# Pre-filled first blocks and rearranged padding of the expert row lists, with earlier b1 loads, later table waits on PE, and part of the low-half cut moved to VectorE

A Trainium2 kernel in raw Bass, reviewed for correctness before it was run.

## The reference

~~~python
import numpy as np
import jax
import jax.numpy as jnp
def _softmax(x, axis=-1):
    return jax.nn.softmax(x, axis=axis)
def _gelu(x):
    return jax.nn.gelu(x, approximate=True)
def _silu(x):
    return jax.nn.silu(x)
def _sigmoid(x):
    return jax.nn.sigmoid(x)
def _layernorm(x, axis=-1, eps=1e-05):
    m = jnp.mean(x, axis=axis, keepdims=True)
    v = jnp.var(x, axis=axis, keepdims=True)
    return (x - m) / jnp.sqrt(v + eps)
def _scatter_add(tgt, idx, src, axis=0):
    return tgt.at[idx].add(src)
def _segment_sum(src, seg, n):
    return jax.ops.segment_sum(src, seg, n)
kernel_name = 'mk_adj_ffn_d1_adj_r2_8df035'
def setup_inputs(seed: int=0):
    np.random.seed(seed)
    _w = jnp.asarray
    def _rec_inputs():
        import jax
        import jax.numpy as jnp
        _gk = jax.random.key(seed)
        x = 4.136e-05 + 0.9999 * jax.random.normal(jax.random.fold_in(_gk, 1), (4096, 256), jnp.float32)
        _a = jax.random.bernoulli(jax.random.fold_in(_gk, 2), 0.000488281, (4096, 4096))
        _a = jnp.logical_or(_a, jnp.swapaxes(_a, -1, -2))
        _a = jnp.logical_or(_a, jnp.eye(4096, dtype=bool))
        _af = _a.astype(jnp.float32)
        adj = _af
        return (x, adj)
    x, adj = _rec_inputs()
    def _L0_gnn_setup():
        import jax, jax.numpy as jnp
        import numpy as np
        N = 8192
        D_IN = 256
        D_OUT = 256
        AVG_DEG = 32.0
        key = jax.random.key(seed)
        k1, k2, k3, k4 = jax.random.split(key, 4)
        p = AVG_DEG / N
        adjacency = (jax.random.uniform(k1, (N, N)) < p).astype(jnp.float32)
        adjacency = jnp.maximum(adjacency, adjacency.T)
        node_degree = jnp.sum(adjacency, axis=1, keepdims=True) + 1.0
        x = jax.random.normal(k2, (N, D_IN), dtype=jnp.float32)
        W = jax.random.normal(k3, (D_IN, D_OUT), dtype=jnp.float32) * (1.0 / np.sqrt(D_IN))
        b = jax.random.normal(k4, (D_OUT,), dtype=jnp.float32) * 0.01
        return {'x': x, 'adjacency': adjacency, 'node_degree': node_degree, 'W': W, 'b': b}
    _L0_gnn_all = _L0_gnn_setup()
    _L0_gnn_in = {k: v for k, v in _L0_gnn_all.items() if k in ('W', 'b')}
    del _L0_gnn_all
    def _L0_ffn_setup():
        import jax, jax.numpy as jnp
        import numpy as np
        IN_DIM = 256
        HID = 512
        E = 16
        TOPK = 2
        key = jax.random.key(seed)
        ks = jax.random.split(key, 8)
        s = 0.02
        x = jax.random.normal(ks[0], (4, 1024, IN_DIM), dtype=jnp.float32)
        Wr = jax.random.normal(ks[1], (IN_DIM, E), dtype=jnp.float32) * s
        br = jnp.zeros((E,), dtype=jnp.float32)
        W1 = jax.random.normal(ks[2], (E, IN_DIM, HID), dtype=jnp.float32) * s
        b1 = jnp.zeros((E, HID), dtype=jnp.float32)
        W2 = jax.random.normal(ks[3], (E, HID, IN_DIM), dtype=jnp.float32) * s
        b2 = jnp.zeros((E, IN_DIM), dtype=jnp.float32)
        return {'x': x, 'Wr': Wr, 'br': br, 'W1': W1, 'b1': b1, 'W2': W2, 'b2': b2}
    _L0_ffn_all = _L0_ffn_setup()
    _L0_ffn_in = {k: v for k, v in _L0_ffn_all.items() if k in ('Wr', 'br', 'W1', 'b1', 'W2', 'b2')}
    del _L0_ffn_all
    return {'x': x, 'adj': adj, 'L0_gnn_W': _L0_gnn_in['W'], 'L0_gnn_b': _L0_gnn_in['b'], 'L0_ffn_Wr': _L0_ffn_in['Wr'], 'L0_ffn_br': _L0_ffn_in['br'], 'L0_ffn_W1': _L0_ffn_in['W1'], 'L0_ffn_b1': _L0_ffn_in['b1'], 'L0_ffn_W2': _L0_ffn_in['W2'], 'L0_ffn_b2': _L0_ffn_in['b2']}
def reference(x, adj, L0_gnn_W, L0_gnn_b, L0_ffn_Wr, L0_ffn_br, L0_ffn_W1, L0_ffn_b1, L0_ffn_W2, L0_ffn_b2):
    import jax
    import jax.numpy as jnp
    def _L0_gnn_ref(x, adjacency, node_degree, W, b):
        import jax, jax.numpy as jnp
        import numpy as np
        N = 8192
        D_IN = 256
        D_OUT = 256
        AVG_DEG = 32.0
        n = adjacency.shape[0]
        a_hat = adjacency + jnp.eye(n, dtype=adjacency.dtype)
        dinv = jax.lax.rsqrt(node_degree)
        a_norm = dinv * a_hat * dinv
        pooled = a_norm @ x + x
        return jax.nn.relu(pooled @ W + b)
    def _L0_ffn_ref(x, Wr, br, W1, b1, W2, b2):
        import jax, jax.numpy as jnp
        import numpy as np
        IN_DIM = 256
        HID = 512
        E = 16
        TOPK = 2
        token_shape = x.shape[:-1]
        xf = x.reshape(-1, x.shape[-1])
        T = xf.shape[0]
        logits = xf @ Wr + br
        probs = jax.nn.softmax(logits, axis=-1)
        topk_w, topk_idx = jax.lax.top_k(probs, TOPK)
        topk_w = topk_w / jnp.maximum(topk_w.sum(-1, keepdims=True), 1e-09)
        combine = jnp.zeros((T, E), dtype=xf.dtype).at[jnp.arange(T)[:, None], topk_idx].add(topk_w)
        y = jnp.zeros_like(xf)
        for e in range(E):
            h = jax.nn.gelu(xf @ W1[e] + b1[e], approximate=False)
            o = h @ W2[e] + b2[e]
            y = y + combine[:, e:e + 1] * o
        y = xf + y
        return y.reshape(*token_shape, IN_DIM)
    deg = jnp.maximum((adj != 0).astype(jnp.float32).sum(-1), 1.0)
    x = x + _L0_gnn_ref(_layernorm(x, axis=-1), adj, deg[..., None], L0_gnn_W, L0_gnn_b)
    x = x + _L0_ffn_ref(_layernorm(x, axis=-1)[None], L0_ffn_Wr, L0_ffn_br, L0_ffn_W1, L0_ffn_b1, L0_ffn_W2, L0_ffn_b2)[0]
    return x
_drawn_inputs = setup_inputs
def setup_inputs(seed=0):
    import zlib
    import numpy as np
    out = dict(_drawn_inputs(seed))
    spreads = {'L0_ffn_br': (0.0, 0.287), 'L0_ffn_b1': (0.0, 0.8), 'L0_ffn_b2': (0.0, 0.272)}
    factors = {'L0_gnn_b': 8.0}
    for name, (base, spread) in spreads.items():
        noise = np.random.default_rng([zlib.crc32(name.encode()), seed]).standard_normal(out[name].shape)
        drawn = base * np.exp(spread * noise) if base else spread * noise
        out[name] = jnp.asarray(drawn.astype(out[name].dtype))
    for name, factor in factors.items():
        out[name] = (out[name] * factor).astype(out[name].dtype)
    return out
~~~

## The kernel before

This version passed the check below.

Parts that the change does not touch are left out, as marked.

~~~python
from contextlib import ExitStack
import numpy as np
import concourse.bass as bass
from concourse import mybir
ALU = mybir.AluOpType
ACT = mybir.ActivationFunctionType
AX_X = mybir.AxisListType.X
F32 = mybir.dt.float32
F16 = mybir.dt.float16
I32 = mybir.dt.int32
U32 = mybir.dt.uint32
P = 128
N = 4096
D = 256
E = 16
H = 512
TOPK = 2
T = N // P
DC = D // P
HC = H // P
CH = 4
CW = N // CH
JC = CW // P
AB = 4
DEPTH = 2
LAG = 6
XR = 4
SG = 2.0 ** 8
QUEUE = ((0, 1), (2, 3))
PADS = ((0, 4), (4, 8), (8, 16))
TURN = 2
Q = 4
PQ = P // Q
RUN = 4
WE = 2 * (DC * H + HC * D)
EARLY = E // 2
G = 2 * CH
GRAPH = 4
XC = CH
XT = T // XC
HW = D + 2
EPS = 1e-5
CAP = N
BLOCKS = N * TOPK // P + E - 1
U = 8
ROUNDS = (BLOCKS + U - 1) // U
LATE = 4
ROOM = CAP + P
PLACES = E * ROOM + P
RW = 272
SX = 2.0 ** 11
SY = 2.0 ** 9
SW = 2.0 ** 8
SH = 2.0 ** 6
def build(nc, x, adj, gnn_W, gnn_b, Wr, br, W1, b1, W2, b2, out):
    ctx = ExitStack()
    def sb(name, shape, dt):
        return ctx.enter_context(nc.sbuf_tensor(name, shape, dt))
    def sem(name):
        return ctx.enter_context(nc.semaphore(name))
    rows = nc.dram_tensor("rows", (PLACES, RW), F32, kind="Internal").ap()
# ... lines 62 to 66 left out
    yh, yl = yparts[:, :, 0:HW], yparts[:, :, HW:HW + D]
    def w_at(e, which, part):
        return e * WE + (2 * which + part) * DC * H
    abuf = sb("abuf", [P, AB * Q * CW], F16)
# ... lines 71 to 108 left out
    xf = sb("xf", [P, 2, D], F32)
    xf_twice = [xf[:, k, :].unsqueeze(1).broadcast_to([P, TOPK, D]) for k in range(2)]
    mean = sb("mean", [P, T], F32)
    rstd = sb("rstd", [P, T], F32)
    st6 = sb("st6", [P, XC, XT, 6], F32)
    var8 = sb("var8", [P, XC, XT], F32)
    dif8 = sb("dif8", [P, XT], F32)
    minus = sb("minus", [P, T], F32)
    shift0 = sb("shift0", [P, T], F32)
    pooled = sb("pooled", [P, D], F32)
    x1 = orows[:, 0, :]
    xfT = orows[:, 1, :]
    parts = [feat[:, k, :, 0:D].bitcast(F16).rearrange("p k (v d) -> p v k d", v=2) for k in range(2)]
    rowinfo = feat[:, :, :, D:D + 2]
    pad_at = sb("pad_at", [1, E], I32)
    warm = sb("warm", [P, 1], F32)
    base = [orows[:, 7 - k, :] for k in range(2)]
    deg = sb("deg", [P, 2], F32)
    bst = sb("bst", [P, 6], F32)
    mv = sb("mv", [P, 2], F32)
    vr = sb("vr", [P, 2], F32)
    bs = sb("bs", [P, 2], F32)
    lg = sb("lg", [P, E], F32)
    ex2 = sb("ex2", [P, 1], F32)
    p8 = sb("p8", [P, 8], F32)
    i8 = sb("i8", [P, 8], U32)
    sc = sb("sc", [P, 8], F32)
    i2 = sb("i2", [P, 2], F32)
# ... lines 137 to 153 left out
    banks = [ctx.enter_context(nc.psum_tensor(f"bank{i}", [P, 512], F32)) for i in range(8)]
    ps_P = banks[0]
    ps_X = banks[1]
    ps_acc = banks[2:4]
# ... lines 158 to 161 left out
    q_h = banks[2:4]
    q_g = banks[4:6]
    q_o = banks[6:8]
    S = {}
    def ev(name):
        if name not in S:
            S[name] = sem(name)
        return S[name]
    def after(eng, name, t):
        eng.wait_ge(ev(name), t + 1)
    def passed(eng):
        eng.sem_inc(ev("passed"), 1)
    CONSTANTS = 14
    base_out = [sem(f"base_out{k}") for k in range(2)]
    x_in = [sem(f"x_in{c}") for c in range(XC)]
    a_in = [sem(f"a_in{k}") for k in range(AB)]
    w_in = [sem(f"w_in{k}") for k in range(2)]
    w_late = [sem(f"w_late{k}") for k in range(2)]
    listed = [sem(f"listed{c}") for c in range(2)]
    padded = [sem(f"padded{k}") for k in range(len(PADS))]
    xg_in = [sem(f"xg_in{c}") for c in range(U)]
    added = [sem(f"added{k}") for k in range(2)]
    def after_added(eng, q, r):
        n = q * (U // 2) + r // 2
        eng.wait_ge(added[r % 2], (n + 1) * 16)
# ... lines 187 to 191 left out
    def load_adj(eng, i, k, b):
        eng.dma_start(arrived[b * PQ:(b + 1) * PQ, k % AB, :, :],
                      adj_v[bass.ds(pair(i, k), 1), k % 2, b, :, :, :].rearrange("n i a c -> i (n a) c"))\
           .then_inc(a_in[k % AB], 16)
    def load_x(eng, c, b):
        eng.dma_start(xin[b * PQ:(b + 1) * PQ, c * XT:(c + 1) * XT, :].rearrange("p (n h) d -> p n (h d)", h=2),
                      x_v[b][:, c * XT // 2:(c + 1) * XT // 2, :]).then_inc(x_in[c], 16)
    consts = [(wr[:, :, :], Wr.rearrange("(c p) n -> p c n", p=P)),
              (b2s, b2),
              (gb, gnn_b.rearrange("(a d) -> a d", a=1).broadcast_to([P, D])),
              (brb[:, :], br.rearrange("(a d) -> a d", a=1).broadcast_to([P, E]))]
    def tile(i, k):
# ... lines 204 to 227 left out
    def late(q, r):
        return (U * q + r) // 2 if isinstance(q, int) and r % 2 and U * q + r < 4 * (E - EARLY) else None
    def w_dram(e, which):
        return (W1, W2)[which][bass.ds(e, 1), :, :].rearrange("a (c p) n -> p (a c) n", p=P)
    def staged(slot, which):
        return wst[:, slot, :].rearrange("p (c n) -> p c n", c=(DC, HC)[which])
    def shift(q, r, k):
# ... lines 235 to 237 left out
    def blk(q, r):
        return q * U + r
    def fixed(q):
        return isinstance(q, int) and q == 0
    def is_block(at, q, r):
        return isinstance(at[0], int) and at == (q, r)
    def in_table(q, r):
        return blk(q, r) - U
    def write_pads(eng, which):
        eng.wait_ge(ev("counted_out"), 1)
        for e in range(*PADS[which]):
            at_place = eng.value_load(pad_at[0:1, e:e + 1], min_val=e * ROOM, max_val=e * ROOM + CAP)
            eng.dma_start(rows[bass.ds(at_place, P), :], pad[:, :]).then_inc(padded[which], 16)
    def after_pads(eng, which):
        first, end = PADS[which]
        eng.wait_ge(padded[which], 16 * (end - first))
    block = ctx.enter_context(nc.Block())
    @block.sync
    def _(sp):
        for b in QUEUE[0]:
            load_x(sp, 0, b)
        sp.dma_start(wg_arrival, gnn_W.rearrange("(c p) n -> p c n", p=P)).then_inc(ev("w_gnn_in"), 16)
        for b in QUEUE[0]:
            load_x(sp, 1, b)
        for dst, src in consts:
            sp.dma_start(dst, src).then_inc(ev("consts_in"), 16)
        for c in (2, 3):
            for b in QUEUE[0] + QUEUE[1]:
                load_x(sp, c, b)
        def store_base(i, k):
            after(sp, "base_made", tile(i, k))
            sp.dma_start(out_v[bass.ds(pair(i, k), 1), k % 2, :, :, :].rearrange("n a i d -> (n a) i d"), base[k % 2])\
              .then_inc(base_out[k % 2], 16)
        def load_b1():
            sp.wait_ge(ev("at_made"), T * CH)
            b1_v = b1.rearrange("(c e) h -> c (e h)", c=CH).unsqueeze(1)
            n = E * H // CH
            for c in range(CH):
                sp.dma_start(b1all[:, c * n:(c + 1) * n], b1_v[c].broadcast_to([P, n])).then_inc(ev("b1_in"), 16)
        def step(i, k):
            t = tile(i, k)
            if is_(t, lambda t: 2 <= t < T + 2):
                store_base(i, k - 2)
            if isinstance(t, int) and t == T:
                load_b1()
            if isinstance(t, int) and t == 0:
                sp.wait_ge(ev("b2_cut"), 1)
                after(sp, "b2_zeros", 0)
                sp.dma_start(b2hl[E:2 * E, :], b2l).then_inc(ev("b2_in"), 16)
            if k % 2 == 0 and is_(t, lambda t: t < T):
                which = k // 2
                if is_(i, lambda i: i >= 1):
                    sp.wait_ge(ev("w_cut"), i * 2 + which - 1)
                sp.dma_start(staged(which, which), w_dram(i, which)).then_inc(w_in[which], 16)
        over_tiles(sp, step)
        def load_block(q, r):
            if not isinstance(q, int) or q > 0:
                after_added(sp, q - 1, r)
            if fixed(q):
                row = r * ROOM
            else:
                passed(sp)
                row = sp.value_load(tab[0:1, bass.ds(in_table(q, r), 1)], min_val=0, max_val=PLACES - P)
            sp.dma_start(xg[r], rows[bass.ds(row, P), :]).then_inc(xg_in[r], 16)
        def load_late(j):
            sp.wait_ge(ev("w_cut"), 2 * EARLY + (j - 1 if j >= 2 else 0))
            sp.dma_start(staged(j % 2, j % 2), w_dram(EARLY + j // 2, j % 2)).then_inc(w_late[j % 2], 16)
        AHEAD = 4
        def bstep(q, r):
            if late(q, r) is not None and late(q, r) + 2 < 2 * (E - EARLY):
                load_late(late(q, r) + 2)
            nxt = shift(q, r, AHEAD)
            if is_block(nxt, 0, PADS[1][0]):
                after_pads(sp, 1)
            if is_block(nxt, 1, 0):
                after(sp, "table_made", 0)
                sp.wait_ge(ev("spare_pads"), 16)
                after_pads(sp, 2)
            if exists(*nxt):
                load_block(*nxt)
        load_late(0)
        load_late(1)
        write_pads(sp, 0)
        for odd in (0, 1):
            sp.wait_ge(listed[odd], 16 * TOPK * T // 2)
        sp.wait_ge(ev("multiplied"), T * CH)
        after_pads(sp, 0)
        for r in range(AHEAD):
            load_block(0, r)
        over_blocks(sp, bstep)
        for b in (BLOCKS - 2, BLOCKS - 1):
            after_added(sp, *divmod(b, U))
    @block.tensor
    def _(pe):
        def own_product(t):
            if is_(t, lambda t: t >= 1):
                after(pe, "own_copied", t - 1)
            pe.matmul(ps_Z[:, 0:D], gb_ones[:, :], gbm[:, :], start=True, stop=False)
            high, low = own_parts(t)
            pe.matmul(ps_Z[:, 0:D], id16[:, :], high, start=False, stop=False)
            pe.matmul(ps_Z[:, 0:D], id16[:, :], low, start=False, stop=True).then_inc(ev("own_made"), 1)
        def xf_T(s, odd):
            after(pe, "xf_made", s)
# ... lines 341 to 393 left out
        def first_tile():
            for n in range(T + LAG):
# ... lines 396 to 400 left out
                if j >= 0:
                    if j % JC == 0:
                        pe.wait_ge(ev("at_made"), j // JC + 1)
                    after(pe, "y_low", j)
                    neighbours(0, j)
# ... lines 406 to 410 left out
        def step(i, k):
# ... lines 412 to 416 left out
            for g in range(G):
                c, half = divmod(g, 2)
                if has_t and not half:
                    pe.wait_ge(ev("at_made"), t * CH + c + 1)
                    if c == 0 and is_(t, lambda t: t >= 2):
                        after(pe, "pooled", t - 2)
# ... lines 423 to 434 left out
                if g == 7 and has_s:
                    logits(s)
        pe.wait_ge(ev("constants"), CONSTANTS)
        pe.wait_ge(ev("w_gnn_in"), 16)
        pe.matmul(ps_P[:, 0:E], ones16[:, :], firsts[:, :], start=True, stop=True)
# ... lines 440 to 447 left out
        def expert_of(q, r):
            if fixed(q):
                return r
            return pe.value_load(tab[0:1, bass.ds(in_table(q, r) + P, 1)], min_val=0, max_val=E - 1)
# ... lines 452 to 460 left out
                wl = wall[:, bass.ds(w_at(e, 0, 1) + c * H, H)]
                for a, w in ((high, wh), (high, wl), (low, wh)):
                    mm = pe.matmul(q_h[r % 2][:, :], a, w, start=n == 0, stop=n == 3 * DC - 1)
                    n += 1
            mm.then_inc(ev("hidden"), 1)
        def hidden_T(q, r):
            after(pe, "gelued", blk(q, r))
            for c in range(HC):
                mm = pe.transpose(q_g[r % 2][:, c * P:(c + 1) * P], hg[r % 2][:, c * P:(c + 1) * P], id32[:, :])
            mm.then_inc(ev("hidden_T"), 1)
        def expert_out(q, r):
            e = expert[r] if r < U - 2 else expert_of(q, r)
            after(pe, "low_cut", blk(q, r))
            if not isinstance(q, int) or blk(q, r) >= 2:
                after(pe, "weighted", blk(q, r) - 2)
            n = 0
            pe.matmul(q_o[r % 2][:, 0:D], sel[:, bass.ds(e, 1)].broadcast_to([P, P]), b2hl[:, :], start=True, stop=False)
            for c in range(HC):
                high, low = hh[:, r % 2, c * P:(c + 1) * P], hl[:, r % 2, c * P:(c + 1) * P]
                wh = wall[:, bass.ds(w_at(e, 1, 0) + c * D, D)]
                wl = wall[:, bass.ds(w_at(e, 1, 1) + c * D, D)]
                for a, w in ((high, wh), (high, wl), (low, wh)):
                    mm = pe.matmul(q_o[r % 2][:, 0:D], a, w, start=False, stop=n == 3 * HC - 1)
                    n += 1
            mm.then_inc(ev("expert_out"), 1)
        pe.wait_ge(ev("table_step"), 14)
        for k, c in enumerate((3, 4)):
            mm = pe.matmul(ps_R[0:1, k * P:(k + 1) * P], tbl[:, c:c + 1], id32[:, :], start=True, stop=True)
        mm.then_inc(ev("table_T"), 1)
        after(pe, "earlier_ready", 0)
        pe.matmul(ps_S[0:1, 0:P], tbl[:, 5:6], id32[:, :], start=True, stop=True).then_inc(ev("earlier_T"), 1)
        after(pe, "table_made", 0)
        after(pe, "earlier_made", 0)
        pe.wait_ge(ev("b2_in"), 16)
        pe.wait_ge(ev("sel_made"), 3)
        tokens_T(0, 0)
        def bstep(q, r):
            prev, prev2, nxt = shift(q, r, -1), shift(q, r, -2), shift(q, r, 1)
            if exists(q, r):
                hidden(q, r)
            if exists(*nxt):
                tokens_T(*nxt)
            if exists(*prev):
                hidden_T(*prev)
            if exists(*prev2):
# ... lines 506 to 508 left out
    def _(act):
        def cut_high_weights(i, which):
            act.wait_ge(w_in[which], i * 16 + 16)
            n = DC * H
            act.activation(wall[:, bass.ds(w_at(i, which, 0), n)], wst[:, which, :], ACT.Copy, scale=SW)\
               .then_inc(ev("w_high"), 1)
        def copy_xf_T(r):
# ... lines 516 to 524 left out
        def high_part(i, k):
# ... lines 526 to 529 left out
            act.activation(parts[k % 2][:, 0, :, :], xf_twice[k % 2], ACT.Copy)\
               .then_inc(ev("high_made"), 1)
        def place_numbers(i, k):
            r = tile(i, k)
# ... lines 534 to 537 left out
        def make_base(i, k):
# ... lines 539 to 544 left out
            after(act, "base_shift", r)
            act.activation(base[k % 2], x1, ACT.Identity, scale=bs[:, 0:1], bias=bs[:, 1:2]).then_inc(ev("base_made"), 1)
        def exps(v):
            after(act, "top_l", v)
# ... lines 549 to 569 left out
        for n in range(T + 2):
# ... lines 571 to 576 left out
            if n == 2:
                act.wait_ge(ev("consts_in"), 16 * len(consts))
                act.activation(gbm[:, :], gb, ACT.Copy, scale=SG).then_inc(ev("gb_high"), 1)
        after(act, "b2_zeros", 0)
        act.activation(b2hl[0:E, :], b2s, ACT.Copy, scale=SW).then_inc(ev("b2_high"), 1)
        def step(i, k):
# ... lines 583 to 589 left out
            if is_(t, lambda t: t < T):
                copy_own(t)
            if has_s:
                make_base(i, k - 1)
            if has_r:
                place_numbers(i, k - 2)
            if has_s:
                copy_xf_T(s)
            if k % 2 == 1 and is_(t, lambda t: t < T):
                cut_high_weights(i, k // 2)
        over_tiles(act, step)
        act.activation(warm[:, :], mhalf[:, 0:1], ACT.Gelu).then_inc(ev("gelu_warm"), 1)
        write_pads(act, 1)
        write_pads(act, 2)
        after(act, "x1_made", T - 1)
        act.wait_ge(ev("multiplied"), T * CH)
        def cut_high_late(j):
            act.wait_ge(w_late[j % 2], j // 2 * 16 + 16)
            n = DC * H
            a = w_at(EARLY + j // 2, j % 2, 0)
            act.activation(wall[:, a:a + n], wst[:, j % 2, :], ACT.Copy, scale=SW).then_inc(ev("w_high"), 1)
        def gelu(q, r):
            after(act, "biased", blk(q, r))
            act.activation(hg[r % 2], hg[r % 2], ACT.Gelu).then_inc(ev("gelued"), 1)
        def cut_high(q, r):
            after(act, "hidden_T", blk(q, r))
            if not isinstance(q, int) or blk(q, r) >= 2:
                after(act, "expert_out", blk(q, r) - 2)
            act.activation(hh[:, r % 2, :], q_g[r % 2][:, :], ACT.Copy, scale=SH).then_inc(ev("high_cut"), 1)
# ... lines 619 to 628 left out
    def _(dve):
        V = dve
# ... lines 631 to 634 left out
        def stats(c):
# ... lines 636 to 638 left out
            V.tensor_tensor(mean[:, c * XT:(c + 1) * XT], m_e, m_o, ALU.add).then_inc(ev("mean_sum"), 1)
            V.tensor_tensor(dif8[:, :], m_e, m_o, ALU.subtract).then_inc(ev("dif"), 1)
            V.tensor_tensor(var8[:, c, :], v_e, v_o, ALU.add).then_inc(ev("var_sum"), 1)
            after(V, "mean_sum", c)
# ... lines 643 to 657 left out
        def transpose_chunk(i, k, c):
            n = tile(i, k) * CH + c
            V.wait_ge(a_in[k % AB], (tile(i, k) - k % AB) * (16 * Q // AB) + 16 * Q)
            if is_(n, lambda n: n >= CH):
                V.wait_ge(ev("multiplied"), n - CH + 1)
            V.transpose(at[:, c, :].bitcast(I32).rearrange("p (n a i) -> p a n i", a=Q, i=PQ),
                        arrived[:, k % AB, :, c * CW // CH:(c + 1) * CW // CH].bitcast(I32)
                        .rearrange("p a (n q) -> p a n q", q=PQ))\
             .then_inc(ev("at_made"), 1)
        def low_y(n):
            after(V, "y_high", n)
            V.scalar_tensor_tensor(out=yl[:, n, :], in0=ps_Y[n % 2][:, 0:D], scalar=SY, in1=yh[:, n, 0:D],
                                   op0=ALU.mult, op1=ALU.subtract).then_inc(ev("y_low"), 1)
        for k in range(XT):
            stats_of(0, k)
        stats(0)
        for c in range(XC):
# ... lines 675 to 685 left out
            if c == 0:
                after(V, "gb_high", 0)
                V.scalar_tensor_tensor(out=gbm[P // 2:P, :], in0=gb[P // 2:P, :], scalar=SG, in1=gbm[P // 2:P, :],
                                       op0=ALU.mult, op1=ALU.subtract).then_inc(ev("gb_cut"), 1)
        after(V, "b2_high", 0)
        V.scalar_tensor_tensor(out=b2l, in0=b2s, scalar=SW, in1=b2hl[0:E, :],
                               op0=ALU.mult, op1=ALU.subtract).then_inc(ev("b2_cut"), 1)
        def degree(s, odd):
            V.wait_ge(ev("multiplied"), s * CH + CH)
            V.tensor_scalar(deg[:, 0:1], ps_acc[odd][:, D:D + 1], 1.0, SY, ALU.max, ALU.mult).then_inc(ev("degree"), 1)
        def one_over_degree(s):
            after(V, "degree", s)
# ... lines 698 to 703 left out
        def residual(s):
# ... lines 705 to 707 left out
            V.scalar_tensor_tensor(out=x1, in0=pooled[:, :], scalar=0.0,
                                   in1=xin[:, bass.ds(s, 1), :].rearrange("p n d -> p (n d)"),
                                   op0=ALU.max, op1=ALU.add).then_inc(ev("x1_made"), 1)
        def x1_stats(s):
            after(V, "x1_made", s)
# ... lines 713 to 717 left out
        def x1_var(s):
            after(V, "x1_aggr", s)
            V.tensor_scalar(vr[:, 0:1], mv[:, 1:2], EPS, SX ** -2, ALU.add, ALU.mult).then_inc(ev("x1_var"), 1)
        def cut_low_weights(i, which):
            after(V, "w_high", i * 2 + which)
            n = DC * H
            V.scalar_tensor_tensor(out=wall[:, bass.ds(w_at(i, which, 1), n)], in0=wst[:, which, :], scalar=SW,
                                   in1=wall[:, bass.ds(w_at(i, which, 0), n)],
                                   op0=ALU.mult, op1=ALU.subtract).then_inc(ev("w_cut"), 1)
        def norm_x1(s, odd):
            after(V, "x1_rstd", s)
# ... lines 729 to 741 left out
        def top_values(r):
# ... lines 743 to 745 left out
            passed(V)
            V.max(p8[:, :], lg[:, :]).then_inc(ev("top_l"), 1)
        def top_indices(r):
            after(V, "top_l", r)
# ... lines 750 to 754 left out
        def one_hots(r, odd):
            after(V, "top_if", r)
            V.tensor_tensor(oh[:, odd, :, :], iota_e[:, :].unsqueeze(1).broadcast_to([P, 2, E]),
                            i2[:, :].unsqueeze(2).broadcast_to([P, 2, E]), ALU.is_equal).then_inc(ev("hot"), 1)
        def mask(r, odd):
            after(V, "hot", r)
# ... lines 761 to 763 left out
        def put_places(i, j):
            v, odd = tile(i, j), j % 2
            after(V, "ranked", v)
            V.tensor_tensor(junk[:, :, :], oh[:, odd, :, :], ps_P[:, 0:E].unsqueeze(1).broadcast_to([P, 2, E]), ALU.mult)\
             .then_inc(ev("place_read"), 1)
            after(V, "exps_made", v)
            V.tensor_scalar(sc[:, 0:1], ex2[:, :], 1.0, 1e-9, ALU.add, ALU.max).then_inc(ev("top_sum"), 1)
            after(V, "place_read", v)
            if is_(v, lambda v: v >= 2):
                V.wait_ge(listed[odd], pair(i, j) * 16 * TOPK)
            if is_(v, lambda v: v >= 1):
                after(V, "placed", v - 1)
            V.tensor_reduce(posf[:, :], junk[:, :, :], AX_X, ALU.add).then_inc(ev("place_sum"), 1)
            after(V, "top_sum", v)
            V.reciprocal(sc[:, 1:2], sc[:, 0:1]).then_inc(ev("top_inv"), 1)
            V.tensor_copy(rowinfo[:, odd, :, 0].bitcast(I32), ids[:, bass.ds(v, 1)].broadcast_to([P, TOPK]))\
             .then_inc(ev("rows_put"), 1)
            after(V, "top_inv", v)
            V.tensor_scalar(rowinfo[:, odd, 0, 1:2], sc[:, 1:2], 1.0 / (SH * SW), None, ALU.mult)\
             .then_inc(ev("weight0_put"), 1)
            V.tensor_scalar(rowinfo[:, odd, 1, 1:2], ex2[:, :], sc[:, 1:2], 1.0 / (SH * SW), ALU.mult, ALU.mult)\
             .then_inc(ev("weight_put"), 1)
        V.wait_ge(ev("constants"), CONSTANTS)
        V.wait_ge(ev("consts_in"), 16 * len(consts))
        V.tensor_scalar(odd_p[:, :], iota_p[:, :], 0.5, -0.25, ALU.mult, ALU.add).then_inc(ev("odd_step"), 1)
        after(V, "odd_step", 0)
        V.tensor_scalar(odd_p[:, :], odd_p[:, :], 2.0 ** 23, None, ALU.add).then_inc(ev("odd_step"), 1)
        after(V, "odd_step", 1)
        V.tensor_scalar(odd_p[:, :], odd_p[:, :], 2.0 ** 23, -2.0, ALU.subtract, ALU.mult).then_inc(ev("odd_step"), 1)
        after(V, "odd_step", 2)
        V.tensor_scalar(odd_p[:, :], odd_p[:, :], iota_p[:, 0:1], None, ALU.add).then_inc(ev("odd_step"), 1)
        def step(i, k):
            t, odd = tile(i, k), k % 2
            s, r = t - 1, t - 2
            has_s = is_(s, lambda s: 0 <= s < T)
            has_r = is_(r, lambda r: 0 <= r < T)
            def turn(j):
                k2, c2 = chunk(k, j, TURN)
                if is_(tile(i, k2), lambda t2: 1 <= t2 < T):
                    transpose_chunk(i, k2, c2)
            if has_s:
                degree(s, 1 - odd)
            if has_r:
                add_router_bias(r)
            if has_s:
                one_over_degree(s)
            if has_r:
                top_values(r)
            if has_s:
                pool_y(s, 1 - odd)
            if has_r:
                top_indices(r)
            if has_s:
                residual(s)
            if has_r:
# ... lines 819 to 823 left out
            if has_s:
                x1_aggr(s)
            if has_r:
                mask(r, odd)
            if has_s:
                x1_var(s)
            turn(0)
            if has_s:
                norm_x1(s, 1 - odd)
            turn(1)
            if has_r:
                put_places(i, k - 2)
            turn(2)
            turn(3)
            if k % 2 == 1 and is_(t, lambda t: t < T):
                cut_low_weights(i, k // 2)
        over_tiles(V, step)
        after(V, "counted", T - 1)
        V.tensor_copy(pad_at[:, :], ps_P[0:1, 0:E]).then_inc(ev("counted_out"), 1)
        V.tensor_copy(run[:, :], ps_P[:, 0:E]).then_inc(ev("run_copied"), 1)
        after(V, "run_copied", 0)
        V.tensor_scalar(cnt[:, :], run[:, :], P / 2 - 0.5, 1.0 / P, ALU.add, ALU.mult).then_inc(ev("table_step"), 1)
        V.wait_ge(ev("table_step"), 1)
        V.tensor_scalar(cnt[:, :], cnt[:, :], 2.0 ** 23, None, ALU.add).then_inc(ev("table_step"), 1)
        V.wait_ge(ev("table_step"), 2)
        V.scalar_tensor_tensor(out=nblk[:, :], in0=cnt[:, :], scalar=2.0 ** 23, in1=first_block[:, :],
                               op0=ALU.subtract, op1=ALU.subtract).then_inc(ev("table_step"), 1)
        V.wait_ge(ev("table_step"), 3)
        V.tensor_scalar(nblk[:, :], nblk[:, :], 0.0, None, ALU.max).then_inc(ev("table_step"), 1)
        V.wait_ge(ev("table_step"), 4)
        V.wait_ge(ev("w_cut"), 2 * EARLY)
        after(V, "tri_made", 0)
        after(V, "base_made", T - 1)
        V.tensor_tensor(tmp3, tri, nblk[:, :].unsqueeze(1).broadcast_to([P, E, E]), ALU.mult)\
         .then_inc(ev("table_step"), 1)
        V.wait_ge(ev("table_step"), 5)
# ... lines 860 to 878 left out
        after(V, "table_T", 0)
        V.tensor_copy(tab[:, :], ps_R[0:1, 0:2 * P]).then_inc(ev("table_made"), 1)
        V.tensor_scalar(tbl[:, 5:6], tbl[:, 1:2], odd_p[:, 0:1], 0.5, ALU.add, ALU.mult)\
         .then_inc(ev("earlier_step"), 1)
# ... lines 883 to 892 left out
        after(V, "low_made", T - 1)
        V.tensor_copy(earlier[:, :], ps_S[0:1, 0:P]).then_inc(ev("earlier_made"), 1)
        after(V, "table_made", 0)
        V.wait_ge(ev("b1_in"), 16 * CH)
        for k in range(2):
            V.wait_ge(base_out[k], 16 * T // 2)
# ... lines 899 to 914 left out
        def cut_low(q, r):
            after(V, "high_cut", blk(q, r))
            V.scalar_tensor_tensor(out=hl[:, r % 2, :], in0=q_g[r % 2][:, :], scalar=SH, in1=hh[:, r % 2, :],
                                   op0=ALU.mult, op1=ALU.subtract).then_inc(ev("low_cut"), 1)
        def weigh(q, r):
            after(V, "expert_out", blk(q, r))
# ... lines 921 to 924 left out
        def cut_low_late(j):
# ... lines 926 to 928 left out
            V.scalar_tensor_tensor(out=wall[:, b:b + n], in0=wst[:, j % 2, :], scalar=SW, in1=wall[:, a:a + n],
                                   op0=ALU.mult, op1=ALU.subtract).then_inc(ev("w_cut"), 1)
        copy_tokens_T(0, 0)
        def bstep(q, r):
# ... lines 933 to 947 left out
    def _(pool):
        L = pool
# ... lines 950 to 954 left out
        L.affine_select(out=id32[:, :], in_=id32[:, :], compare_op=ALU.not_equal, fill=1.0, base=0,
                        pattern=[[-1, P]], channel_multiplier=1).then_inc(ev("p_id32"), 1)
        L.wait_ge(ev("p_id32"), 2)
        L.tensor_copy(id16[:, :], id32[:, :]).then_inc(ev("constants"), 1)
        L.wait_ge(ev("p_ones16"), 1)
        L.affine_select(out=before[:, :], in_=ones16[:, :], compare_op=ALU.is_gt, fill=0.0, base=0,
                        pattern=[[1, P]], channel_multiplier=-1).then_inc(ev("constants"), 1)
        L.iota(iota_e[:, :], [[1, E]], base=0, channel_multiplier=0, allow_small_or_imprecise_dtypes=True)\
         .then_inc(ev("constants"), 1)
        L.iota(iota_p[:, :], [[0, 1]], base=0, channel_multiplier=1, allow_small_or_imprecise_dtypes=True)\
         .then_inc(ev("constants"), 1)
        for a in range(Q):
            L.wait_ge(ev("constants"), 4 + a)
            L.iota(ids[a * PQ:(a + 1) * PQ, :], [[2 * PQ, T // 2], [1, 2]], base=a * CW, channel_multiplier=2)\
             .then_inc(ev("constants"), 1)
        L.wait_ge(ev("constants"), 4 + Q)
        L.affine_select(out=rest[:, :], in_=ones16[:, :], compare_op=ALU.is_ge, fill=0.0, base=0,
                        pattern=[[-1, P]], channel_multiplier=1).then_inc(ev("constants"), 1)
        L.iota(run[:, :], [[ROOM, E]], base=0, channel_multiplier=0, allow_small_or_imprecise_dtypes=True)\
         .then_inc(ev("p_run"), 1)
        after(L, "p_run", 0)
        L.affine_select(out=run[:, :], in_=run[:, :], compare_op=ALU.is_ge, fill=0.0, base=0,
                        pattern=[[0, E]], channel_multiplier=-1).then_inc(ev("p_run"), 1)
        after(L, "p_run", 1)
        L.tensor_copy(firsts[:, :], run[:, :]).then_inc(ev("constants"), 1)
        for half in (0, 1):
            L.iota(first_block[:, half * EARLY:E - EARLY + half * EARLY], [[ROOM // P, EARLY]],
                   base=half * EARLY * ROOM // P + 1 - half, channel_multiplier=0,
                   allow_small_or_imprecise_dtypes=True).then_inc(ev("constants"), 1)
        L.memset(mhalf[:, :], -0.5).then_inc(ev("constants"), 1)
        L.memset(pad[:, :], 0.0).then_inc(ev("pad_zero"), 1)
        L.memset(feat[:, :, :, D:RW], 0.0).then_inc(ev("constants"), 1)
        after(L, "pad_zero", 0)
        L.iota(pad[:, D:D + 1].bitcast(I32), [[0, 1]], base=N, channel_multiplier=1).then_inc(ev("pad_made"), 1)
        L.memset(sel[:, :], 0.0).then_inc(ev("sel_made"), 1)
        for k in range(2):
            L.wait_ge(ev("sel_made"), 1 + k)
            L.affine_select(out=sel[:, :], in_=sel[:, :], compare_op=ALU.not_equal, fill=SH, base=-E * k,
                            pattern=[[-1, E]], channel_multiplier=1).then_inc(ev("sel_made"), 1)
        def rstd0(c):
            after(L, "var_ready", c)
            cols = slice(c * XT, (c + 1) * XT)
            L.tensor_tensor(rstd[:, cols], var8[:, c, :], mhalf[:, :], ALU.pow).then_inc(ev("rstd_made"), 1)
# ... lines 998 to 1007 left out
        rstd0(3)
        after(L, "pad_made", 0)
        L.dma_start(rows[E * ROOM:PLACES, :], pad[:, :]).then_inc(ev("spare_pads"), 16)
        L.wait_ge(ev("constants"), CONSTANTS)
        L.memset(tri, 1.0).then_inc(ev("tri_ones"), 1)
        after(L, "tri_ones", 0)
        L.affine_select(out=tri, in_=tri, compare_op=ALU.is_ge, fill=0.0, base=0,
                        pattern=[[1, E], [-1, E]], channel_multiplier=0).then_inc(ev("tri_made"), 1)
        def more_adj(i, k):
            t = tile(i, k)
            if is_(t, lambda t: t >= AB):
                L.wait_ge(ev("at_made"), t * CH - (AB - 1) * CH)
            for b in range(Q):
                load_adj(L, i, k, b)
        def rstd1(s):
            after(L, "x1_var", s)
            L.tensor_tensor(vr[:, 1:2], vr[:, 0:1], mhalf[:, 0:1], ALU.pow).then_inc(ev("x1_rstd"), 1)
        def low_part(s, odd):
            after(L, "high_made", s)
            L.tensor_tensor(parts[odd][:, 1, :, :], xf_twice[odd], parts[odd][:, 0, :, :], ALU.subtract)\
             .then_inc(ev("low_made"), 1)
        def list_tokens(s, odd):
            after(L, "placed", s)
            after(L, "rows_put", s)
            after(L, "weight0_put", s)
            after(L, "weight_put", s)
            after(L, "high_made", s)
            after(L, "low_made", s)
            passed(L)
            for k in range(TOPK):
                at_place = bass.IndirectOffsetOnAxis(ap=posi[:, odd, k:k + 1].bitcast(U32), axis=0)
                L.indirect_dma_start(rows, at_place, feat[:, odd, k, :], None).then_inc(listed[odd], 16)
        def step(i, k):
            t, odd = tile(i, k), k % 2
            s, r = t - 1, t - 2
            if is_(t, lambda t: t + AB - 1 < T):
                more_adj(i, k + AB - 1)
            if is_(s, lambda s: 0 <= s < T):
                rstd1(s)
            if is_(r, lambda r: 0 <= r < T):
                low_part(r, odd)
                list_tokens(r, odd)
        over_tiles(L, step)
        for k in range(2):
            L.wait_ge(base_out[k], 16 * T // 2)
        def add_results(q, r):
            after(L, "weighted", blk(q, r))
            if not isinstance(q, int) or blk(q, r) >= 2:
                after_added(L, *shift(q, r, -2))
            if fixed(q):
                if r >= 1:
                    L.wait_ge(added[(r + 1) % 2], 16 * ((r + 1) // 2))
            else:
# ... lines 1061 to 1066 left out
        def bstep(q, r):
            prev2 = shift(q, r, -2)
            if is_block(prev2, 1, 0):
                after(L, "earlier_made", 0)
            if exists(*prev2):
                add_results(*prev2)
        over_blocks(L, bstep)
    ctx.close()
_INS = ['x', 'adj', 'L0_gnn_W', 'L0_gnn_b', 'L0_ffn_Wr', 'L0_ffn_br', 'L0_ffn_W1', 'L0_ffn_b1', 'L0_ffn_W2', 'L0_ffn_b2']
_OUTS = [((N, D), 'float32')]
def kernel(**inputs):
# ... lines 1078 to 1083 left out
    for name in _INS:
        a = _np.ascontiguousarray(inputs[name])
        arrays[f"in_{name}_dram"] = a
        args.append(nc.dram_tensor(f"in_{name}_dram", a.shape, _mybir.dt.from_np(a.dtype), kind="ExternalInput").ap())
    for i, (shape, dtype) in enumerate(_OUTS):
        dt = _mybir.dt.from_np(_np.dtype(dtype))
        args.append(nc.dram_tensor(f"out_{i}_dram", shape, dt, kind="ExternalOutput").ap())
# ... lines 1091 to 1095 left out
~~~

## The change

The change shortens the gap between the graph phase and the expert blocks. The first 128 rows of each of the eight fixed experts are filled with pad rows before any token is scattered, so SP can load the fixed blocks as soon as all tokens are listed. The tail pads are placed no lower than an expert's second block, and those of experts 0..7 are written while the fixed blocks run. The `b1` loads start as each adjacency slot falls free, the last two low-half cuts move from GpSimd to VectorE, and PE waits for the table only at the first `expert_out`.

~~~diff
--- before.py
+++ after.py
@@ -26,9 +26,9 @@
 LAG = 6
 XR = 4
 SG = 2.0 ** 8
 QUEUE = ((0, 1), (2, 3))
-PADS = ((0, 4), (4, 8), (8, 16))
+PADS = ((0, 2), (2, 4), (4, 6), (6, 8), (8, 16))
 TURN = 2
 Q = 4
 PQ = P // Q
 RUN = 4
@@ -120,8 +120,9 @@
     xfT = orows[:, 1, :]
     parts = [feat[:, k, :, 0:D].bitcast(F16).rearrange("p k (v d) -> p v k d", v=2) for k in range(2)]
     rowinfo = feat[:, :, :, D:D + 2]
     pad_at = sb("pad_at", [1, E], I32)
+    pad_least = sb("pad_least", [1, E], F32)
     warm = sb("warm", [P, 1], F32)
     base = [orows[:, 7 - k, :] for k in range(2)]
     deg = sb("deg", [P, 2], F32)
     bst = sb("bst", [P, 6], F32)
@@ -170,9 +171,9 @@
     def after(eng, name, t):
         eng.wait_ge(ev(name), t + 1)
     def passed(eng):
         eng.sem_inc(ev("passed"), 1)
-    CONSTANTS = 14
+    CONSTANTS = 15
     base_out = [sem(f"base_out{k}") for k in range(2)]
     x_in = [sem(f"x_in{c}") for c in range(XC)]
     a_in = [sem(f"a_in{k}") for k in range(AB)]
     w_in = [sem(f"w_in{k}") for k in range(2)]
@@ -263,24 +264,26 @@
             sp.dma_start(dst, src).then_inc(ev("consts_in"), 16)
         for c in (2, 3):
             for b in QUEUE[0] + QUEUE[1]:
                 load_x(sp, c, b)
+        after(sp, "pad_made", 0)
+        sp.dma_start(rows[0:U * ROOM, :].rearrange("(e r) w -> r e w", r=ROOM)[0:P, :, :],
+                     pad[:, :].unsqueeze(1).broadcast_to([P, U, RW])).then_inc(ev("first_pads"), 16)
         def store_base(i, k):
             after(sp, "base_made", tile(i, k))
             sp.dma_start(out_v[bass.ds(pair(i, k), 1), k % 2, :, :, :].rearrange("n a i d -> (n a) i d"), base[k % 2])\
               .then_inc(base_out[k % 2], 16)
-        def load_b1():
-            sp.wait_ge(ev("at_made"), T * CH)
-            b1_v = b1.rearrange("(c e) h -> c (e h)", c=CH).unsqueeze(1)
+        b1_v = b1.rearrange("(c e) h -> c (e h)", c=CH).unsqueeze(1)
+        def load_b1(c):
+            sp.wait_ge(ev("at_made"), (T - AB + c + 1) * CH)
             n = E * H // CH
-            for c in range(CH):
-                sp.dma_start(b1all[:, c * n:(c + 1) * n], b1_v[c].broadcast_to([P, n])).then_inc(ev("b1_in"), 16)
+            sp.dma_start(b1all[:, c * n:(c + 1) * n], b1_v[c].broadcast_to([P, n])).then_inc(ev("b1_in"), 16)
         def step(i, k):
             t = tile(i, k)
             if is_(t, lambda t: 2 <= t < T + 2):
                 store_base(i, k - 2)
-            if isinstance(t, int) and t == T:
-                load_b1()
+            if isinstance(t, int) and T - 2 <= t < T + 2:
+                load_b1(t - T + 2)
             if isinstance(t, int) and t == 0:
                 sp.wait_ge(ev("b2_cut"), 1)
                 after(sp, "b2_zeros", 0)
                 sp.dma_start(b2hl[E:2 * E, :], b2l).then_inc(ev("b2_in"), 16)
@@ -306,23 +309,22 @@
         def bstep(q, r):
             if late(q, r) is not None and late(q, r) + 2 < 2 * (E - EARLY):
                 load_late(late(q, r) + 2)
             nxt = shift(q, r, AHEAD)
-            if is_block(nxt, 0, PADS[1][0]):
-                after_pads(sp, 1)
+            if fixed(q) and r < len(PADS) - 1:
+                write_pads(sp, r)
             if is_block(nxt, 1, 0):
                 after(sp, "table_made", 0)
                 sp.wait_ge(ev("spare_pads"), 16)
-                after_pads(sp, 2)
+                for which in range(len(PADS)):
+                    after_pads(sp, which)
             if exists(*nxt):
                 load_block(*nxt)
         load_late(0)
         load_late(1)
-        write_pads(sp, 0)
         for odd in (0, 1):
             sp.wait_ge(listed[odd], 16 * TOPK * T // 2)
         sp.wait_ge(ev("multiplied"), T * CH)
-        after_pads(sp, 0)
         for r in range(AHEAD):
             load_block(0, r)
         over_blocks(sp, bstep)
         for b in (BLOCKS - 2, BLOCKS - 1):
@@ -469,8 +471,11 @@
                 mm = pe.transpose(q_g[r % 2][:, c * P:(c + 1) * P], hg[r % 2][:, c * P:(c + 1) * P], id32[:, :])
             mm.then_inc(ev("hidden_T"), 1)
         def expert_out(q, r):
             e = expert[r] if r < U - 2 else expert_of(q, r)
+            if is_block((q, r), 0, 0):
+                after(pe, "table_made", 0)
+                after(pe, "earlier_made", 0)
             after(pe, "low_cut", blk(q, r))
             if not isinstance(q, int) or blk(q, r) >= 2:
                 after(pe, "weighted", blk(q, r) - 2)
             n = 0
@@ -488,10 +493,8 @@
             mm = pe.matmul(ps_R[0:1, k * P:(k + 1) * P], tbl[:, c:c + 1], id32[:, :], start=True, stop=True)
         mm.then_inc(ev("table_T"), 1)
         after(pe, "earlier_ready", 0)
         pe.matmul(ps_S[0:1, 0:P], tbl[:, 5:6], id32[:, :], start=True, stop=True).then_inc(ev("earlier_T"), 1)
-        after(pe, "table_made", 0)
-        after(pe, "earlier_made", 0)
         pe.wait_ge(ev("b2_in"), 16)
         pe.wait_ge(ev("sel_made"), 3)
         tokens_T(0, 0)
         def bstep(q, r):
@@ -598,10 +601,9 @@
             if k % 2 == 1 and is_(t, lambda t: t < T):
                 cut_high_weights(i, k // 2)
         over_tiles(act, step)
         act.activation(warm[:, :], mhalf[:, 0:1], ACT.Gelu).then_inc(ev("gelu_warm"), 1)
-        write_pads(act, 1)
-        write_pads(act, 2)
+        write_pads(act, len(PADS) - 1)
         after(act, "x1_made", T - 1)
         act.wait_ge(ev("multiplied"), T * CH)
         def cut_high_late(j):
             act.wait_ge(w_late[j % 2], j // 2 * 16 + 16)
@@ -782,8 +784,12 @@
             V.tensor_scalar(rowinfo[:, odd, 0, 1:2], sc[:, 1:2], 1.0 / (SH * SW), None, ALU.mult)\
              .then_inc(ev("weight0_put"), 1)
             V.tensor_scalar(rowinfo[:, odd, 1, 1:2], ex2[:, :], sc[:, 1:2], 1.0 / (SH * SW), ALU.mult, ALU.mult)\
              .then_inc(ev("weight_put"), 1)
+        def low_part(r, odd):
+            after(V, "high_made", r)
+            V.tensor_tensor(parts[odd][:, 1, :, :], xf_twice[odd], parts[odd][:, 0, :, :], ALU.subtract)\
+             .then_inc(ev("low_made"), 1)
         V.wait_ge(ev("constants"), CONSTANTS)
         V.wait_ge(ev("consts_in"), 16 * len(consts))
         V.tensor_scalar(odd_p[:, :], iota_p[:, :], 0.5, -0.25, ALU.mult, ALU.add).then_inc(ev("odd_step"), 1)
         after(V, "odd_step", 0)
@@ -802,8 +808,10 @@
                 if is_(tile(i, k2), lambda t2: 1 <= t2 < T):
                     transpose_chunk(i, k2, c2)
             if has_s:
                 degree(s, 1 - odd)
+            if isinstance(r, int) and r == T - 1:
+                low_part(r, odd)
             if has_r:
                 add_router_bias(r)
             if has_s:
                 one_over_degree(s)
@@ -832,15 +840,17 @@
                 norm_x1(s, 1 - odd)
             turn(1)
             if has_r:
                 put_places(i, k - 2)
+            if isinstance(r, int) and r == T - 2:
+                low_part(r, odd)
             turn(2)
             turn(3)
             if k % 2 == 1 and is_(t, lambda t: t < T):
                 cut_low_weights(i, k // 2)
         over_tiles(V, step)
         after(V, "counted", T - 1)
-        V.tensor_copy(pad_at[:, :], ps_P[0:1, 0:E]).then_inc(ev("counted_out"), 1)
+        V.tensor_tensor(pad_at[:, :], ps_P[0:1, 0:E], pad_least[:, :], ALU.max).then_inc(ev("counted_out"), 1)
         V.tensor_copy(run[:, :], ps_P[:, 0:E]).then_inc(ev("run_copied"), 1)
         after(V, "run_copied", 0)
         V.tensor_scalar(cnt[:, :], run[:, :], P / 2 - 0.5, 1.0 / P, ALU.add, ALU.mult).then_inc(ev("table_step"), 1)
         V.wait_ge(ev("table_step"), 1)
@@ -981,8 +991,10 @@
             L.iota(first_block[:, half * EARLY:E - EARLY + half * EARLY], [[ROOM // P, EARLY]],
                    base=half * EARLY * ROOM // P + 1 - half, channel_multiplier=0,
                    allow_small_or_imprecise_dtypes=True).then_inc(ev("constants"), 1)
         L.memset(mhalf[:, :], -0.5).then_inc(ev("constants"), 1)
+        L.iota(pad_least[:, :], [[ROOM, E]], base=P, channel_multiplier=0, allow_small_or_imprecise_dtypes=True)\
+         .then_inc(ev("constants"), 1)
         L.memset(pad[:, :], 0.0).then_inc(ev("pad_zero"), 1)
         L.memset(feat[:, :, :, D:RW], 0.0).then_inc(ev("constants"), 1)
         after(L, "pad_zero", 0)
         L.iota(pad[:, D:D + 1].bitcast(I32), [[0, 1]], base=N, channel_multiplier=1).then_inc(ev("pad_made"), 1)
@@ -1032,8 +1044,10 @@
             after(L, "weight0_put", s)
             after(L, "weight_put", s)
             after(L, "high_made", s)
             after(L, "low_made", s)
+            if is_(s, lambda s: s == 0):
+                L.wait_ge(ev("first_pads"), 16)
             passed(L)
             for k in range(TOPK):
                 at_place = bass.IndirectOffsetOnAxis(ap=posi[:, odd, k:k + 1].bitcast(U32), axis=0)
                 L.indirect_dma_start(rows, at_place, feat[:, odd, k, :], None).then_inc(listed[odd], 16)
@@ -1043,10 +1057,11 @@
             if is_(t, lambda t: t + AB - 1 < T):
                 more_adj(i, k + AB - 1)
             if is_(s, lambda s: 0 <= s < T):
                 rstd1(s)
+            if is_(r, lambda r: 0 <= r < T - 2):
+                low_part(r, odd)
             if is_(r, lambda r: 0 <= r < T):
-                low_part(r, odd)
                 list_tokens(r, odd)
         over_tiles(L, step)
         for k in range(2):
             L.wait_ge(base_out[k], 16 * T // 2)
~~~

## The check

The check is the build for the chip, then a run in the instruction-level simulator with its race detector on. The run must end, and the outputs must be finite and agree with the reference within bounds. The ways it can end:

A. it passes
B. a data race: two accesses to the same memory (SBUF, PSUM or DRAM) that nothing orders, a PSUM bank conflict among them
C. a semaphore race: a wait that different increments can meet, or an increment or clear that is not ordered with a wait and can change what the wait sees
D. deadlock or hang: instructions wait on each other for ever, whether the build finds the cycle, the simulator stops, or the run times out
E. NaN or inf turns up in an output or on the way
F. wrong values: finite, but they differ from the reference by more than the check allows
G. a read of memory that was never written or still holds another tile's data, or an access out of bounds
H. the build refuses the kernel: no space, an operand or instruction that the hardware rules do not allow, or a check of the builder such as low-precision accumulation
I. the chip stops the program with an error

## The review, before the run

**Pad rows in `rows` (least trusted).** Each expert owns `ROOM` = 4224 rows starting at e·4224. The old pad start was the running end e·4224 + count, so rows count..count+127 were always filled. The new start is `V.tensor_tensor(pad_at[:, :], ps_P[0:1, 0:E], pad_least[:, :], ALU.max)`. Here `pad_least` comes from `L.iota(pad_least[:, :], [[ROOM, E]], base=P, ...)`, which is e·4224 + 128 for all sixteen experts.

That is sound only where the first 128 rows are pre-filled. The pre-fill is `rows[0:U * ROOM, :]` with U = 8, so it covers experts 0..7 only.

Experts 8..15 have no fixed block. `first_block` for the second half has base `EARLY*ROOM//P`, without the extra one, so `nblk` = ceil(count/128). An expert e ≥ 8 with 1..127 tokens therefore gets one table block at row e·4224. With count = 50, rows 0..49 are tokens, the pad goes to rows 128..255, and nothing ever writes rows 50..127. `load_block` then reads all 128 rows into `xg`.

**Do the inputs reach this?** Router noise is about 0.02·√256 = 0.32 per logit, and `br` has spread 0.287. The second-best rival logit sits near 0.53 with spread about 0.16. Selection probability is then about Φ((b − 0.53)/0.36), and fewer than 128 of 4096 tokens means b below about −0.14. That is roughly 0.3 per expert, so about 95% for at least one of eight. The lowest of eight biases, near −0.41, gives a count of a few tens. A count of zero would be harmless but is unlikely.

**Consequence.** Unwritten DRAM holds NaN in the simulator. It enters `xg`, then the PE transposes, `hidden` and GELU. The row number in column D is also NaN bits. The scatter may drop such a row, since real pads already carry numbers from N upward. The NaN is still met on the way, and it can spread to real tokens if a transpose multiplies by the identity.

**Checked and found safe**
- Experts 0..7: the first block is pre-filled, and `L.wait_ge(ev("first_pads"), 16)` precedes the first scatter. SP's `listed` waits carry that order to the loads.
- Tail pads against fixed loads: pads start at or after e·4224 + 128, so the bytes are disjoint. The highest end is e·4224 + 4096 + 128 = (e+1)·4224, in bounds.
- `padded` counts: 2·16 = 32 for each of the first four groups and 8·16 = 128 for the last. All five are awaited before block (1,0).
- `CONSTANTS` goes from 14 to 15 with exactly one new increment, placed after the intermediate waits.
- `pad_at`: one PSUM input, one SBUF input, integers below 2^24.
- SP's `pad_made` wait comes after all its x loads, and the Pool work before it needs nothing from SP.
- `b1all` quarter c (8 KiB) matches one `abuf` slot of 8 KiB if the two share storage. Its last tile is 28 + c, and the wait is (T−AB+c+1)·CH = 116, 120, 124, 128. Four loads give 64 on `b1_in`.
- Those loads need tiles 30 and 31 to be static. The `t + AB - 1 < T` test on adjacency loads already requires the last round to be peeled.
- `low_made`: Pool gives 30 increments and VectorE the last two. `norm_x1(31)` overwrites the xf half read by tile 29's cut and should order VectorE after the 30th, though its waits are not shown.

**Residual doubts**
- `low_part(31)` leads its VectorE step, so ScalarE must run `high_part(31)` before `exps(31)`. That order is hidden.
- The delayed `table_made` and `earlier_made` waits on PE require `ps_R` and `ps_S` not to share a bank with `tokens_T` or early `hidden`. The assignment is hidden. The table itself is first needed by PE only after `expert_out(0,0)`.

The root is a never-written read, so G is close. It most likely surfaces as NaN.

Chances: A 9%, B 6%, C 2%, D 4%, E 45%, F 6%, G 26%, H 1%, I 1%.

Forecast: E.

## The result

The version produced NaN or inf.

~~~text
NonfiniteError: rows has 29104 nan elements, 83.59375%
~~~

## The repair

A later version passed the same check. Against the failing version:

~~~diff
--- before.py
+++ after.py
@@ -166,19 +166,19 @@
     S = {}
     def ev(name):
         if name not in S:
             S[name] = sem(name)
         return S[name]
     def after(eng, name, t):
         eng.wait_ge(ev(name), t + 1)
     def passed(eng):
         eng.sem_inc(ev("passed"), 1)
-    CONSTANTS = 15
+    CONSTANTS = 16
     base_out = [sem(f"base_out{k}") for k in range(2)]
     x_in = [sem(f"x_in{c}") for c in range(XC)]
     a_in = [sem(f"a_in{k}") for k in range(AB)]
     w_in = [sem(f"w_in{k}") for k in range(2)]
     w_late = [sem(f"w_late{k}") for k in range(2)]
     listed = [sem(f"listed{c}") for c in range(2)]
     padded = [sem(f"padded{k}") for k in range(len(PADS))]
     xg_in = [sem(f"xg_in{c}") for c in range(U)]
     added = [sem(f"added{k}") for k in range(2)]
@@ -986,20 +986,21 @@
         L.affine_select(out=run[:, :], in_=run[:, :], compare_op=ALU.is_ge, fill=0.0, base=0,
                         pattern=[[0, E]], channel_multiplier=-1).then_inc(ev("p_run"), 1)
         after(L, "p_run", 1)
         L.tensor_copy(firsts[:, :], run[:, :]).then_inc(ev("constants"), 1)
         for half in (0, 1):
             L.iota(first_block[:, half * EARLY:E - EARLY + half * EARLY], [[ROOM // P, EARLY]],
                    base=half * EARLY * ROOM // P + 1 - half, channel_multiplier=0,
                    allow_small_or_imprecise_dtypes=True).then_inc(ev("constants"), 1)
         L.memset(mhalf[:, :], -0.5).then_inc(ev("constants"), 1)
-        L.iota(pad_least[:, :], [[ROOM, E]], base=P, channel_multiplier=0, allow_small_or_imprecise_dtypes=True)\
-         .then_inc(ev("constants"), 1)
+        for first, end in ((0, U), (U, E)):
+            L.iota(pad_least[:, first:end], [[ROOM, end - first]], base=first * ROOM + (P if first == 0 else 0),
+                   channel_multiplier=0, allow_small_or_imprecise_dtypes=True).then_inc(ev("constants"), 1)
         L.memset(pad[:, :], 0.0).then_inc(ev("pad_zero"), 1)
         L.memset(feat[:, :, :, D:RW], 0.0).then_inc(ev("constants"), 1)
         after(L, "pad_zero", 0)
         L.iota(pad[:, D:D + 1].bitcast(I32), [[0, 1]], base=N, channel_multiplier=1).then_inc(ev("pad_made"), 1)
         L.memset(sel[:, :], 0.0).then_inc(ev("sel_made"), 1)
         for k in range(2):
             L.wait_ge(ev("sel_made"), 1 + k)
             L.affine_select(out=sel[:, :], in_=sel[:, :], compare_op=ALU.not_equal, fill=SH, base=-E * k,
                             pattern=[[-1, E]], channel_multiplier=1).then_inc(ev("sel_made"), 1)
@@ -1039,19 +1040,19 @@
             L.tensor_tensor(parts[odd][:, 1, :, :], xf_twice[odd], parts[odd][:, 0, :, :], ALU.subtract)\
              .then_inc(ev("low_made"), 1)
         def list_tokens(s, odd):
             after(L, "placed", s)
             after(L, "rows_put", s)
             after(L, "weight0_put", s)
             after(L, "weight_put", s)
             after(L, "high_made", s)
             after(L, "low_made", s)
-            if is_(s, lambda s: s == 0):
+            if isinstance(s, int) and s == 0:
                 L.wait_ge(ev("first_pads"), 16)
             passed(L)
             for k in range(TOPK):
                 at_place = bass.IndirectOffsetOnAxis(ap=posi[:, odd, k:k + 1].bitcast(U32), axis=0)
                 L.indirect_dma_start(rows, at_place, feat[:, odd, k, :], None).then_inc(listed[odd], 16)
         def step(i, k):
             t, odd = tile(i, k), k % 2
             s, r = t - 1, t - 2
             if is_(t, lambda t: t + AB - 1 < T):
~~~

## Which parts matter

Each of these was run through the same check:

- only the part of the repair at lines 175 to 175 (from `CONSTANTS = 15`) of the failing version: deadlocked ("DeadlockException: Deadlock detected! / simulate(): machine quiescent with 24 timeline(s) still parked — deadlock: /   core 0 I-1033: parked on SemWait { wait: SyncWait { sync_type: semaphore, id: 147, ant_name: Some("constants"), wait_mode: sem_ge_imm, wait_value: Some(16), wait_reg: None }, receive_overhead_ns: 12 }")
- only the part of the repair at lines 995 to 996 (from `L.iota(pad_least[:, :], [[ROOM, E]], base=P, channel_multiplier=0, all`) of the failing version: passed the check
- only the part of the repair at lines 1048 to 1048 (from `if is_(s, lambda s: s == 0):`) of the failing version: produced NaN or inf, as before

## Why

**The fault.** The change gave pad placement a lower bound and a pre-fill, and the two cover different sets of experts.

- The pre-fill `rows[0:U * ROOM, :]` with U = 8 writes rows 0..127 of experts 0..7.
- The bound `L.iota(pad_least[:, :], [[ROOM, E]], base=P, ...)` is e·4224 + 128 for all sixteen experts.
- `V.tensor_tensor(pad_at[:, :], ps_P[0:1, 0:E], pad_least[:, :], ALU.max)` then moves the pad of any expert with fewer than 128 tokens up to row 128.

For experts 8..15 nothing else writes the rows from the token count to 127. Before the change, `V.tensor_copy(pad_at[:, :], ps_P[0:1, 0:E])` put the pad at the running end, so rows count..count+127 were always written.

**From the fault to the message.** One block load, `sp.dma_start(xg[r], rows[bass.ds(row, P), :])`, reads 128 × 272 = 34816 elements. The tool counts 29104 nan elements in `rows`. 29104 / 272 = 107 rows exactly, and 107 / 128 = 83.59375%, which is the printed share.

So 107 rows of one 128-row load were never written. That fits an expert among 8..15 with 21 tokens: rows 0..20 hold tokens, rows 21..127 hold nothing, and the pad sits at rows 128..255. An expert there with 128 or more tokens has its pad at its running end and is complete. Experts 0..7 are pre-filled. The simulator fills unwritten memory with NaN, so the message arises at the load from `rows`, before any arithmetic.

**The repair.** The lines that matter are the two-part `pad_least` loop. It keeps the 128-row lower bound for experts 0..7 (`first == 0`) and uses plain e·4224 for experts 8..15. There the maximum is again the running end, so with 21 tokens the pad fills rows 21..148. The missing rows are now written, so this is a cure and does not merely quiet the check. Run alone, it passed.

`CONSTANTS = 16` matches the count, because the loop makes two increments where there was one. It does not touch the fault. Run alone it deadlocked. In code order, Pool's fifteenth and last `constants` increment is `L.memset(feat[:, :, :, D:RW], 0.0)`, and Pool's own wait for `CONSTANTS` follows later; PE and VectorE have such a wait too. A wait for 16 waits for an increment that no instruction makes. The message does not say which engine I-1033 is on.

With the loop but still `CONSTANTS = 15`, there are sixteen increments. The waits can then be met before the `feat` memset has finished. That run passed, so no harm was shown, but the full repair closes the gap.

The `isinstance(s, int) and s == 0` line has nothing to do with this failure. Run alone, it produced NaN or inf as before.

**Not settled.** The run does not name the expert. `is_` is left out above, so why its line was changed cannot be read. How the table is built, and how unused blocks are pointed, is also left out.

## On a chip

By the code, the harm would be real: the block load would take 107 rows of whatever that DRAM holds, including the row number and weight in columns D and D+1, in place of pad rows numbered from N upward. A leftover row number that names a real token could add a wrong result to it, but what unwritten DRAM holds on a chip and how `add_results` treats such rows are not shown, and this was not run.

## The review in hindsight

The review named the cause and the right letter. The deciding step was to compare the two ranges: the pre-fill "covers experts 0..7 only", while `pad_least` holds "e·4224 + 128 for all sixteen experts". It then read `first_block` to see that an expert from 8 up gets a table block at its first row.

Its estimate of the router biases put the smallest count at "a few tens". The message fits an expert with 21 tokens, though it does not show that this is the smallest count, so testing whether the inputs reach the gap was worth the effort.

One detail was off. The review said that the NaN "enters `xg`, then the PE transposes, `hidden` and GELU", and considered whether the scatter might drop the row. The message names `rows` and its share is of a 128 × 272 slice, so the check objected at the load itself. Downstream spread was not needed for the failure. This also bears on the 26% it gave to G: here a read of never-written DRAM is reported as a non-finite source.

## What to carry to other kernels

When a change splits one filling step into a pre-fill and a bounded tail, write down the index range of each and check that together they cover every row that a later load reads, for every group. Try a group smaller than one block in each class of groups. When an initialiser is split in two, update the awaited semaphore total with it: here the raised total alone deadlocked, and the split alone passed while leaving one increment outside the wait. A printed count divided by the row width can give the number of rows that were missed, as it did here.
